# A change to a kernel

A Trainium2 kernel in Tile for eight cores. Each change is traced through the code before it is run; then its result is given, and at the end why.

## The inputs

From the reference program:

~~~python
kernel_name = 'mk_adj_resnorm_d2_adj_r2_68d674'
_drawn_inputs = setup_float32
def setup_float32(seed: int=0):
    np.random.seed(seed)
    _w = jnp.asarray
    def _rec_inputs():
        import jax
        import jax.numpy as jnp
        _gk = jax.random.key(0)
        x = -0.000929 + 1 * jax.random.normal(jax.random.fold_in(_gk, 1), (8192, 64), jnp.float32)
        _a = jax.random.bernoulli(jax.random.fold_in(_gk, 2), 0.000488281, (8192, 8192))
        _a = jnp.logical_or(_a, jnp.swapaxes(_a, -1, -2))
        _a = jnp.logical_or(_a, jnp.eye(8192, dtype=bool))
        _af = _a.astype(jnp.float32)
        adj = _af
        return (x, adj)
    x, adj = _rec_inputs()
    def _L0_gnn_setup():
        import jax, jax.numpy as jnp
        import numpy as np
        N = 8192
        D_IN = 64
        D_OUT = 64
        EDGE_P = 0.002
        key = jax.random.key(0)
        kx, ka, kw = jax.random.split(key, 3)
        X = jax.random.normal(kx, (N, D_IN), dtype=jnp.float32)
        adj = (jax.random.uniform(ka, (N, N)) < EDGE_P).astype(jnp.float32)
        W = jax.random.normal(kw, (D_OUT, 2 * D_IN), dtype=jnp.float32) * (1.0 / np.sqrt(2 * D_IN))
        return {'X': X, 'adj': adj, 'W': W}
    _L0_gnn_all = _L0_gnn_setup()
    _L0_gnn_in = {k: v for k, v in _L0_gnn_all.items() if k in ('W',)}
    del _L0_gnn_all
    def _L1_gnn_setup():
        import jax, jax.numpy as jnp
        import numpy as np
        N = 8192
        IN_C = 64
        OUT_C = 64
        key = jax.random.key(0)
        k1, k2, k3 = jax.random.split(key, 3)
        x = jax.random.normal(k1, (N, IN_C), dtype=jnp.float32)
        adj = jax.random.uniform(k2, (N, N), dtype=jnp.float32)
        scale = jnp.sqrt(6.0 / (IN_C + OUT_C))
        weight = jax.random.uniform(k3, (IN_C, OUT_C), dtype=jnp.float32, minval=-scale, maxval=scale)
        return {'x': x, 'adj': adj, 'weight': weight}
    _L1_gnn_all = _L1_gnn_setup()
    _L1_gnn_in = {k: v for k, v in _L1_gnn_all.items() if k in ('weight',)}
    del _L1_gnn_all
    return {'x': x, 'adj': adj, 'L0_gnn_W': _L0_gnn_in['W'], 'L1_gnn_weight': _L1_gnn_in['weight']}
def setup_float32(seed=0):
    import zlib
    import numpy as np
    out = dict(_drawn_inputs(seed))
    spreads = {}
    factors = {}
    for name, (base, spread) in spreads.items():
        noise = np.random.default_rng([zlib.crc32(name.encode()), seed]).standard_normal(out[name].shape)
        drawn = base * np.exp(spread * noise) if base else spread * noise
        out[name] = jnp.asarray(drawn.astype(out[name].dtype))
    for name, factor in factors.items():
        out[name] = (out[name] * factor).astype(out[name].dtype)
    return out
def setup_inputs():
    return {k: jnp.asarray(v).astype(jnp.bfloat16) for k, v in setup_float32(0).items()}
~~~

## The kernel

This version passes the check below.

~~~python
from concourse import bass, mybir
from concourse.masks import make_identity
BF = mybir.dt.bfloat16
F32 = mybir.dt.float32
ALU = mybir.AluOpType
N, D, R = 8192, 64, 8
NT = 8
NCH = 64
EPS = 1e-5
def input_shard_spec():
    return {"adj": (("core_a", "core_b", "hbm"), None)}
def kernel(tc, ins, outs):
    nc = tc.nc
    x, adj, W, Wg = ins["x"], ins["adj"], ins["L0_gnn_W"], ins["L1_gnn_weight"]
    out = outs[0]
    pid = nc.sync.partition_id()
    from contextlib import ExitStack
    with ExitStack() as st:
        big = st.enter_context(tc.sbuf_pool(name="big", bufs=1))
        work = st.enter_context(tc.sbuf_pool(name="work", bufs=3))
        psA = st.enter_context(tc.psum_pool(name="psA", bufs=2))
        psB = st.enter_context(tc.psum_pool(name="psB", bufs=1))
        xs = big.tile([128, NCH, D], BF, name="xs")
        xm = big.tile([128, NT, D], BF, name="xm")
        wsb = big.tile([D, 2 * D], BF, name="wsb")
        wg = big.tile([D, D], BF, name="wg")
        at = [big.tile([128, NCH, 128], BF, name=f"at{t}") for t in range(NT)]
        ident = big.tile([128, 128], BF, name="ident")
        ye = big.tile([128, NCH, 66], BF, name="ye")
        w1t = big.tile([D, D], BF, name="w1t")
        w2t = big.tile([D, D], BF, name="w2t")
        bd2 = big.tile([128, 128], BF, name="bd2")
        bd1 = big.tile([128, 128], BF, name="bd1")
        xw1 = big.tile([128, NT, D], F32, name="xw1")
        x1 = big.tile([128, NT, D], F32, name="x1")
        zm = big.tile([128, NT, D], BF, name="zm")
        zall = big.tile([128, R, NT, D], BF, name="zall")
        ym = big.tile([128, NT, D], BF, name="ym")
        yall = big.tile([128, R, NT, D], BF, name="yall")
        nc.scalar.dma_start(out=wsb[:], in_=W[:, :])
        nc.scalar.dma_start(out=wg[:], in_=Wg[:, :])
        nc.scalar.dma_start(out=xs[:], in_=x[:, :].rearrange("(c p) f -> p c f", p=128))
        nc.sync.dma_start(out=xm[:], in_=x[bass.ds(pid * 1024, 1024), :].rearrange("(t p) f -> p t f", p=128))
        for t in range(NT):
            nc.sync.dma_start_transpose(out=at[t][:], in_=adj[t * 128:(t + 1) * 128, :])
        epst = big.tile([128, 1], F32, name="epst")
        nc.vector.memset(epst[:], EPS)
        make_identity(nc, ident[:])
        nc.vector.memset(ye[:], 1.0)
        nc.vector.memset(bd1[:], 0.0)
        nc.vector.memset(bd2[:], 0.0)
        pw = psA.tile([128, 128], BF, name="pt")
        nc.tensor.transpose(pw[0:128, 0:D], wsb[:], ident[0:D, 0:D])
        wt = work.tile([128, D], BF, name="wt")
        nc.vector.tensor_copy(wt[:], pw[:, 0:D])
        nc.vector.tensor_copy(bd1[0:D, 0:D], wt[0:D, :])
        nc.vector.tensor_copy(bd2[D:128, D:128], wt[D:128, :])
        nc.sync.dma_start(out=bd1[D:128, D:128], in_=wt[0:D, :])
        nc.sync.dma_start(out=bd2[0:D, 0:D], in_=wt[D:128, :])
        def pair(src, k, bd):
            p1 = psA.tile([128, 128], BF, name="pt")
            nc.tensor.transpose(p1[:], src[:, 2 * k:2 * k + 2, :].rearrange("p c f -> p (c f)"), ident[:])
            s1 = work.tile([128, 128], BF, name="s1")
            nc.vector.tensor_copy(s1[:], p1[:])
            p2 = psA.tile([128, 128], F32, name="p2")
            nc.tensor.matmul(p2[:], lhsT=s1[:], rhs=bd[:], start=True, stop=True)
            return p2
        for k in range(NCH // 2):
            p2 = pair(xs, k, bd2)
            nc.scalar.copy(ye[:, 2 * k:2 * k + 2, 0:D], p2[:].rearrange("p (c f) -> p c f", c=2))
        for k in range(NT // 2):
            p2 = pair(xm, k, bd1)
            nc.scalar.copy(xw1[:, 2 * k:2 * k + 2, :], p2[:].rearrange("p (c f) -> p c f", c=2))
        def layernorm(u, dst):
            st6 = work.tile([128, 6], F32, name="st6")
            mv = work.tile([128, 2], F32, name="mv")
            nc.vector.bn_stats(st6[:], u[:])
            nc.vector.bn_aggr(mv[:], st6[:])
            rstd = work.tile([128, 1], F32, name="rstd")
            nc.scalar.activation(rstd[:], mv[:, 1:2], mybir.ActivationFunctionType.Sqrt, bias=epst[:], scale=1.0)
            nc.vector.reciprocal(rstd[:], rstd[:])
            nc.vector.tensor_scalar(dst, u[:], mv[:, 0:1], rstd[:], op0=ALU.subtract, op1=ALU.mult)
        for t in range(NT):
            pa = psB.tile([128, 66], F32, name="pa")
            for c in range(NCH):
                nc.tensor.matmul(pa[:, 0:65], lhsT=at[t][:, c, :], rhs=ye[:, c, 0:65], start=(c == 0), stop=(c == NCH - 1))
            deg = work.tile([128, 1], F32, name="deg")
            nc.vector.tensor_scalar(deg[:], pa[:, 64:65], 1.0, None, op0=ALU.max)
            rd = work.tile([128, 1], F32, name="rd")
            nc.vector.reciprocal(rd[:], deg[:])
            h = work.tile([128, D], F32, name="h")
            nc.vector.scalar_tensor_tensor(h[:], pa[:, 0:D], rd[:], xw1[:, t, :], op0=ALU.mult, op1=ALU.add)
            u = work.tile([128, D], F32, name="u")
            nc.vector.scalar_tensor_tensor(u[:], h[:], 0.0, xm[:, t, :], op0=ALU.max, op1=ALU.add)
            layernorm(u, x1[:, t, :])
            xb = work.tile([128, D], BF, name="xb")
            nc.scalar.copy(xb[:], x1[:, t, :])
            pt = psA.tile([128, 128], BF, name="pt")
            nc.tensor.transpose(pt[0:D, :], xb[:], ident[:])
            s1 = work.tile([D, 128], BF, name="s1z")
            nc.vector.tensor_copy(s1[:], pt[0:D, :])
            pz = psA.tile([128, 128], F32, name="p2")
            nc.tensor.matmul(pz[:, 0:D], lhsT=s1[:], rhs=wg[:], start=True, stop=True)
            nc.scalar.copy(zm[:, t, :], pz[:, 0:D])
        def gather(dst, src):
            with tc.collective(replica_groups=[list(range(8))], shared_outs=[dst[:]], sems=1) as cc:
                (recv,) = cc.sems
                inc = cc.remote_dma_broadcast_einops(dst[:], src[:], remote_sem=recv, repeat="R p t f -> S p R t f")
                cc.wait_inc(recv, 16, acquire=[dst[:]])
        gather(zall, zm)
        for t in range(NT):
            pa = psB.tile([128, 66], F32, name="pa")
            for c in range(NCH):
                nc.tensor.matmul(pa[:, 0:D], lhsT=at[t][:, c, :], rhs=zall[:, c // NT, c % NT, :], start=(c == 0), stop=(c == NCH - 1))
            u = work.tile([128, D], F32, name="u")
            nc.vector.tensor_tensor(u[:], pa[:, 0:D], x1[:, t, :], op=ALU.add)
            layernorm(u, ym[:, t, :])
        gather(yall, ym)
        ov = out[:, :].rearrange("(r t p) f -> p r t f", r=R, p=128)
        nc.sync.dma_start(out=ov, in_=yall[:])
~~~

## The check

Each version is built for the chip and then run in the instruction-level simulator with its race detector on. The run must end, and the outputs must be finite and agree with the reference within bounds. A version can fail by a data race, a semaphore race, a deadlock, NaN or inf, wrong values, a read of memory that it has not written, or a refusal by the build. The simulator fills memory that was never written with NaN and refuses most reads of bytes that still belong to an earlier tile. Tile gives a tile its slot at its first write; tiles of one tag take their slots in the order in which the code first writes them, while other ready work may be reordered; a deadlock over slots is found when the kernel is built.

## Change 1, to the kernel above

~~~diff
--- before.py
+++ after.py
@@ -1,120 +1,243 @@
+from contextlib import ExitStack
 from concourse import bass, mybir
 from concourse.masks import make_identity
 BF = mybir.dt.bfloat16
 F32 = mybir.dt.float32
 ALU = mybir.AluOpType
+ACTF = mybir.ActivationFunctionType
+ET = mybir.EngineType
 N, D, R = 8192, 64, 8
 NT = 8
 NCH = 64
 EPS = 1e-5
+GROUPS = [list(range(8))]
 def input_shard_spec():
-    return {"adj": (("core_a", "core_b", "hbm"), None)}
+    return {}
 def kernel(tc, ins, outs):
     nc = tc.nc
     x, adj, W, Wg = ins["x"], ins["adj"], ins["L0_gnn_W"], ins["L1_gnn_weight"]
     out = outs[0]
-    pid = nc.sync.partition_id()
-    from contextlib import ExitStack
+    pid = nc.gpsimd.partition_id()
+    pid_sp = nc.sync.partition_id()
     with ExitStack() as st:
         big = st.enter_context(tc.sbuf_pool(name="big", bufs=1))
-        work = st.enter_context(tc.sbuf_pool(name="work", bufs=3))
-        psA = st.enter_context(tc.psum_pool(name="psA", bufs=2))
-        psB = st.enter_context(tc.psum_pool(name="psB", bufs=1))
-        xs = big.tile([128, NCH, D], BF, name="xs")
-        xm = big.tile([128, NT, D], BF, name="xm")
+        shr = st.enter_context(tc.sbuf_pool(name="shr", bufs=1))
+        work = st.enter_context(tc.sbuf_pool(name="work", bufs=2))
+        stage = st.enter_context(tc.sbuf_pool(name="stage", bufs=6))
+        pT = st.enter_context(tc.psum_pool(name="pT", bufs=2))
+        pL = st.enter_context(tc.psum_pool(name="pL", bufs=2))
+        pM = st.enter_context(tc.psum_pool(name="pM", bufs=2))
+        pA = st.enter_context(tc.psum_pool(name="pA", bufs=1))
+        xs = shr.tile([128, R, NT * D], BF, name="xs", tag="s0")
+        sT = shr.tile([128, R, 4, 128], BF, name="sT", tag="s1")
         wsb = big.tile([D, 2 * D], BF, name="wsb")
         wg = big.tile([D, D], BF, name="wg")
-        at = [big.tile([128, NCH, 128], BF, name=f"at{t}") for t in range(NT)]
+        at = [big.tile([128, 32, 128, 2], BF, name=f"at{t}") for t in range(NT)]
         ident = big.tile([128, 128], BF, name="ident")
         ye = big.tile([128, NCH, 66], BF, name="ye")
-        w1t = big.tile([D, D], BF, name="w1t")
-        w2t = big.tile([D, D], BF, name="w2t")
-        bd2 = big.tile([128, 128], BF, name="bd2")
-        bd1 = big.tile([128, 128], BF, name="bd1")
+        wt = big.tile([128, 2 * D], BF, name="wt")
+        wcc = big.tile([D, D], BF, name="wcc")
+        xm = big.tile([128, NT, D], BF, name="xm")
+        sx = big.tile([128, 4, 128], BF, name="sx")
         xw1 = big.tile([128, NT, D], F32, name="xw1")
         x1 = big.tile([128, NT, D], F32, name="x1")
-        zm = big.tile([128, NT, D], BF, name="zm")
-        zall = big.tile([128, R, NT, D], BF, name="zall")
+        zm = [big.tile([128, 1, D], BF, name=f"zm{t}") for t in range(NT)]
         ym = big.tile([128, NT, D], BF, name="ym")
-        yall = big.tile([128, R, NT, D], BF, name="yall")
-        nc.scalar.dma_start(out=wsb[:], in_=W[:, :])
-        nc.scalar.dma_start(out=wg[:], in_=Wg[:, :])
-        nc.scalar.dma_start(out=xs[:], in_=x[:, :].rearrange("(c p) f -> p c f", p=128))
-        nc.sync.dma_start(out=xm[:], in_=x[bass.ds(pid * 1024, 1024), :].rearrange("(t p) f -> p t f", p=128))
-        for t in range(NT):
-            nc.sync.dma_start_transpose(out=at[t][:], in_=adj[t * 128:(t + 1) * 128, :])
         epst = big.tile([128, 1], F32, name="epst")
-        nc.vector.memset(epst[:], EPS)
-        make_identity(nc, ident[:])
-        nc.vector.memset(ye[:], 1.0)
-        nc.vector.memset(bd1[:], 0.0)
-        nc.vector.memset(bd2[:], 0.0)
-        pw = psA.tile([128, 128], BF, name="pt")
-        nc.tensor.transpose(pw[0:128, 0:D], wsb[:], ident[0:D, 0:D])
-        wt = work.tile([128, D], BF, name="wt")
-        nc.vector.tensor_copy(wt[:], pw[:, 0:D])
-        nc.vector.tensor_copy(bd1[0:D, 0:D], wt[0:D, :])
-        nc.vector.tensor_copy(bd2[D:128, D:128], wt[D:128, :])
-        nc.sync.dma_start(out=bd1[D:128, D:128], in_=wt[0:D, :])
-        nc.sync.dma_start(out=bd2[0:D, 0:D], in_=wt[D:128, :])
-        def pair(src, k, bd):
-            p1 = psA.tile([128, 128], BF, name="pt")
-            nc.tensor.transpose(p1[:], src[:, 2 * k:2 * k + 2, :].rearrange("p c f -> p (c f)"), ident[:])
-            s1 = work.tile([128, 128], BF, name="s1")
-            nc.vector.tensor_copy(s1[:], p1[:])
-            p2 = psA.tile([128, 128], F32, name="p2")
-            nc.tensor.matmul(p2[:], lhsT=s1[:], rhs=bd[:], start=True, stop=True)
-            return p2
-        for k in range(NCH // 2):
-            p2 = pair(xs, k, bd2)
-            nc.scalar.copy(ye[:, 2 * k:2 * k + 2, 0:D], p2[:].rearrange("p (c f) -> p c f", c=2))
-        for k in range(NT // 2):
-            p2 = pair(xm, k, bd1)
-            nc.scalar.copy(xw1[:, 2 * k:2 * k + 2, :], p2[:].rearrange("p (c f) -> p c f", c=2))
-        def layernorm(u, dst):
-            st6 = work.tile([128, 6], F32, name="st6")
-            mv = work.tile([128, 2], F32, name="mv")
-            nc.vector.bn_stats(st6[:], u[:])
-            nc.vector.bn_aggr(mv[:], st6[:])
-            rstd = work.tile([128, 1], F32, name="rstd")
-            nc.scalar.activation(rstd[:], mv[:, 1:2], mybir.ActivationFunctionType.Sqrt, bias=epst[:], scale=1.0)
-            nc.vector.reciprocal(rstd[:], rstd[:])
-            nc.vector.tensor_scalar(dst, u[:], mv[:, 0:1], rstd[:], op0=ALU.subtract, op1=ALU.mult)
-        for t in range(NT):
-            pa = psB.tile([128, 66], F32, name="pa")
-            for c in range(NCH):
-                nc.tensor.matmul(pa[:, 0:65], lhsT=at[t][:, c, :], rhs=ye[:, c, 0:65], start=(c == 0), stop=(c == NCH - 1))
-            deg = work.tile([128, 1], F32, name="deg")
-            nc.vector.tensor_scalar(deg[:], pa[:, 64:65], 1.0, None, op0=ALU.max)
-            rd = work.tile([128, 1], F32, name="rd")
-            nc.vector.reciprocal(rd[:], deg[:])
-            h = work.tile([128, D], F32, name="h")
-            nc.vector.scalar_tensor_tensor(h[:], pa[:, 0:D], rd[:], xw1[:, t, :], op0=ALU.mult, op1=ALU.add)
-            u = work.tile([128, D], F32, name="u")
-            nc.vector.scalar_tensor_tensor(u[:], h[:], 0.0, xm[:, t, :], op0=ALU.max, op1=ALU.add)
-            layernorm(u, x1[:, t, :])
-            xb = work.tile([128, D], BF, name="xb")
-            nc.scalar.copy(xb[:], x1[:, t, :])
-            pt = psA.tile([128, 128], BF, name="pt")
-            nc.tensor.transpose(pt[0:D, :], xb[:], ident[:])
-            s1 = work.tile([D, 128], BF, name="s1z")
-            nc.vector.tensor_copy(s1[:], pt[0:D, :])
-            pz = psA.tile([128, 128], F32, name="p2")
-            nc.tensor.matmul(pz[:, 0:D], lhsT=s1[:], rhs=wg[:], start=True, stop=True)
-            nc.scalar.copy(zm[:, t, :], pz[:, 0:D])
-        def gather(dst, src):
-            with tc.collective(replica_groups=[list(range(8))], shared_outs=[dst[:]], sems=1) as cc:
-                (recv,) = cc.sems
-                inc = cc.remote_dma_broadcast_einops(dst[:], src[:], remote_sem=recv, repeat="R p t f -> S p R t f")
-                cc.wait_inc(recv, 16, acquire=[dst[:]])
-        gather(zall, zm)
-        for t in range(NT):
-            pa = psB.tile([128, 66], F32, name="pa")
-            for c in range(NCH):
-                nc.tensor.matmul(pa[:, 0:D], lhsT=at[t][:, c, :], rhs=zall[:, c // NT, c % NT, :], start=(c == 0), stop=(c == NCH - 1))
-            u = work.tile([128, D], F32, name="u")
-            nc.vector.tensor_tensor(u[:], pa[:, 0:D], x1[:, t, :], op=ALU.add)
-            layernorm(u, ym[:, t, :])
-        gather(yall, ym)
-        ov = out[:, :].rearrange("(r t p) f -> p r t f", r=R, p=128)
-        nc.sync.dma_start(out=ov, in_=yall[:])
+        with tc.manual_schedule(engines={ET.PE, ET.SP, ET.DVE, ET.Activation}):
+            nc.sync.dma_start(out=wsb[:], in_=W[:, :])
+            nc.sync.dma_start(out=wg[:], in_=Wg[:, :])
+            xv = x[:, :].rearrange("(g r kp t) f -> r g kp (t f)", g=4, r=R, t=NT)
+            for r in range(R):
+                (nc.sync if r % 2 == 0 else nc.scalar).dma_start(out=xs[:, r, :], in_=xv[r])
+            pieces = {}
+            def rows_of(t, ib):
+                rows = adj[bass.ds(pid_sp * 256 + 2048 * ib, 256), :]
+                return rows.rearrange("(kp t) (g c) -> t g kp c", t=NT, g=4)[t]
+            def load(t, halves=1):
+                for h in range(halves):
+                    w = 2048 // halves
+                    for ib in range(4):
+                        s = stage.tile([128, w], BF, name="stg")
+                        nc.sync.dma_start(out=s[:], in_=rows_of(t, ib)[:, :, h * w:(h + 1) * w])
+                        pieces[t, h, ib] = (s, w)
+            def flip(t, ib, h=0):
+                s, w = pieces[t, h, ib]
+                nr = w // 256
+                iv = s[:].bitcast(F32).rearrange("p (r k b) -> p r b k", r=nr, b=4)
+                of = at[t][:, h * nr * 4:(h + 1) * nr * 4, :, :].rearrange("p a i two -> p a (i two)").bitcast(F32)
+                ov = of[:, :, ib * 32:(ib + 1) * 32].rearrange("p (r b) i -> p r b i", b=4)
+                nc.vector.transpose(ov, iv)
+            for t in range(NT):
+                load(t, 2 if t == NT - 1 else 1)
+            nc.vector.memset(epst[:], EPS)
+            make_identity(nc, ident[:])
+            nc.gpsimd.memset(ye[:, :, 64:66], 1.0)
+            cen = work.tile([D, D], F32, name="cen")
+            nc.vector.tensor_scalar(cen[:], ident[0:D, 0:D], 1.0 / D, None, op0=ALU.subtract)
+            pw3 = pM.tile([128, 2 * D], BF, name="pm")
+            for h in range(2):
+                for w in range(2):
+                    nc.tensor.transpose(pw3[h * D:(h + 1) * D, w * D:(w + 1) * D], wsb[:, w * D:(w + 1) * D], ident[0:D, 0:D])
+            nc.vector.tensor_copy(wt[:], pw3[:])
+            for r2 in range(R // 2):
+                pt = pT.tile([128, 8, 128], BF, name="pt")
+                for k in range(8):
+                    nc.tensor.transpose(pt[:, k, :], xs[:, r2 * 2 + k // 4, (k % 4) * 128:(k % 4 + 1) * 128], ident[:])
+                if r2 % 2 == 0:
+                    nc.vector.tensor_copy(sT[:, r2 * 2:r2 * 2 + 2, :, :].rearrange("p r q k -> p (r q) k"), pt[:])
+                else:
+                    nc.scalar.copy(sT[:, r2 * 2:r2 * 2 + 2, :, :].rearrange("p r q k -> p (r q) k"), pt[:])
+            for r in range(R):
+                py = pM.tile([128, 8, D], F32, name="pm")
+                for k in range(8):
+                    h = k % 2
+                    nc.tensor.matmul(py[:, k, :], lhsT=sT[h * D:(h + 1) * D, r, k // 2, :],
+                                     rhs=wt[h * D:(h + 1) * D, D:2 * D], start=True, stop=True)
+                if r % 2 == 0:
+                    nc.vector.tensor_copy(ye[:, r * 8:r * 8 + 8, 0:D], py[:])
+                else:
+                    nc.scalar.copy(ye[:, r * 8:r * 8 + 8, 0:D], py[:])
+            nc.gpsimd.tensor_copy(sx[:].rearrange("p q k -> p (q k)"),
+                                  sT[:].rearrange("p r q k -> p r (q k)")[:, bass.ds(pid, 1), :].rearrange("p a k -> p (a k)"))
+            nc.gpsimd.tensor_copy(xm[:].rearrange("p t f -> p (t f)"),
+                                  xs[:, bass.ds(pid, 1), :].rearrange("p a k -> p (a k)"))
+            py = pM.tile([128, 8, D], F32, name="pm")
+            for k in range(8):
+                h = k % 2
+                nc.tensor.matmul(py[:, k, :], lhsT=sx[h * D:(h + 1) * D, k // 2, :],
+                                 rhs=wt[h * D:(h + 1) * D, 0:D], start=True, stop=True)
+            nc.scalar.copy(xw1[:], py[:])
+            wf = work.tile([D, D], F32, name="wf")
+            nc.scalar.copy(wf[:], wg[:])
+            pw = pM.tile([128, 128], F32, name="pm")
+            nc.tensor.matmul(pw[0:D, 0:D], lhsT=wf[:], rhs=cen[:], start=True, stop=True)
+            wtc = work.tile([D, D], F32, name="wtc")
+            nc.scalar.copy(wtc[:], pw[0:D, 0:D])
+            pw2 = pM.tile([128, 128], F32, name="pm")
+            nc.tensor.matmul(pw2[0:D, 0:D], lhsT=wtc[:], rhs=cen[:], start=True, stop=True)
+            nc.scalar.copy(wcc[:], pw2[0:D, 0:D])
+            zall = shr.tile([128, R, NT, D], BF, name="zall", tag="s0")
+            yall = shr.tile([128, R, NT, D], BF, name="yall", tag="s1")
+            def lhs(t, r, tau):
+                return at[t][:, r * 4 + tau // 2, :, tau % 2]
+            pas, us = {}, {}
+            def l1(t, rs):
+                if t not in pas:
+                    pas[t] = pL.tile([128, 66], F32, name="pa")
+                for r in rs:
+                    for tau in range(NT):
+                        nc.tensor.matmul(pas[t][:, 0:65], lhsT=lhs(t, r, tau), rhs=ye[:, r * 8 + tau, 0:65],
+                                         start=(r == 0 and tau == 0), stop=(r == R - 1 and tau == NT - 1))
+            def postA(t):
+                pa = pas[t]
+                deg = work.tile([128, 1], F32, name="deg")
+                nc.vector.tensor_scalar(deg[:], pa[:, 64:65], 1.0, None, op0=ALU.max)
+                nc.vector.reciprocal(deg[:], deg[:])
+                h = work.tile([128, D], F32, name="h")
+                nc.vector.scalar_tensor_tensor(h[:], pa[:, 0:D], deg[:], xw1[:, t, :], op0=ALU.mult, op1=ALU.add)
+                ub = work.tile([128, D], BF, name="ub")
+                nc.vector.scalar_tensor_tensor(ub[:], h[:], 0.0, xm[:, t, :], op0=ALU.max, op1=ALU.add)
+                u = work.tile([128, D], F32, name="u")
+                nc.vector.scalar_tensor_tensor(u[:], h[:], 0.0, xm[:, t, :], op0=ALU.max, op1=ALU.add)
+                st6 = work.tile([128, 6], F32, name="st6")
+                mv = work.tile([128, 2], F32, name="mv")
+                nc.vector.bn_stats(st6[:], u[:])
+                nc.vector.bn_aggr(mv[:], st6[:])
+                rstd = work.tile([128, 1], F32, name="rstd")
+                nc.scalar.activation(rstd[:], mv[:, 1:2], ACTF.Sqrt, bias=epst[:], scale=1.0)
+                us[t] = (ub, u, mv, rstd)
+            def post_tr(t):
+                ub = us[t][0]
+                pt = pM.tile([128, 128], BF, name="pm")
+                nc.tensor.transpose(pt[0:D, :], ub[:], ident[:])
+                uT = work.tile([D, 128], BF, name="uT")
+                nc.scalar.copy(uT[:], pt[0:D, :])
+                us[t] += (uT,)
+            def post_mm(t):
+                ub, u, mv, rstd, uT = us[t]
+                pz = pM.tile([128, D], F32, name="pm")
+                nc.tensor.matmul(pz[:], lhsT=uT[:], rhs=wcc[:], start=True, stop=True)
+                us[t] += (pz,)
+            def postB(t):
+                ub, u, mv, rstd, uT, pz = us[t]
+                nc.vector.reciprocal(rstd[:], rstd[:])
+                nc.vector.tensor_scalar(zm[t][:, 0, :], pz[:], rstd[:], None, op0=ALU.mult)
+                nc.gpsimd.tensor_scalar(x1[:, t, :], u[:], mv[:, 0:1], rstd[:], op0=ALU.subtract, op1=ALU.mult)
+            acc = [pA.tile([128, 4, D], F32, name=f"acc{g}") for g in range(2)]
+            started = [False, False]
+            left = {(t, tau) for t in range(NT) for tau in range(NT)}
+            def l2(units):
+                for t, tau in units:
+                    left.remove((t, tau))
+                    g = t // 4
+                    done = not any(q[0] // 4 == g for q in left)
+                    for r in range(R):
+                        nc.tensor.matmul(acc[g][:, t % 4, :], lhsT=lhs(t, r, tau), rhs=zall[:, r, tau, :],
+                                         start=not started[g], stop=done and r == R - 1, skip_group_check=True)
+                        started[g] = True
+            def avail(tmax, taumax):
+                return sorted((q for q in left if q[0] <= tmax and q[1] <= taumax), key=lambda q: (q[1], q[0]))
+            with tc.collective(replica_groups=GROUPS, shared_outs=[zall[:], yall[:]], sems=NT + 2) as cc:
+                def send(dst, src, k):
+                    inc = cc.remote_dma_broadcast_einops(dst, src, remote_sem=cc.sems[k], repeat="R p t f -> S p R t f")
+                    cc.wait_inc(cc.sems[k], inc, acquire=[dst])
+                def send_z(t):
+                    send(zall[:, :, t:t + 1, :], zm[t][:], t)
+                for t in range(NT):
+                    last = t == NT - 1
+                    if not last:
+                        for ib in range(4):
+                            flip(t, ib)
+                            if t > 0 and ib == 1:
+                                postA(t - 1)
+                                post_tr(t - 1)
+                                post_mm(t - 1)
+                            if t > 0 and ib == 2:
+                                postB(t - 1)
+                                send_z(t - 1)
+                                l2(avail(t - 1, t - 2))
+                        l1(t, range(R))
+                    else:
+                        for h in range(2):
+                            for ib in range(4):
+                                flip(t, ib, h)
+                                if h == 0 and ib == 3:
+                                    postA(t - 1)
+                                    post_tr(t - 1)
+                                    post_mm(t - 1)
+                                if h == 1 and ib == 1:
+                                    postB(t - 1)
+                                    send_z(t - 1)
+                                    l2(avail(t - 1, t - 2))
+                            l1(t, range(4 * h, 4 * h + 4))
+                t = NT - 1
+                postA(t)
+                un = avail(t, t - 2)
+                l2(un[:2])
+                post_tr(t)
+                l2(un[2:3])
+                post_mm(t)
+                postB(t)
+                send_z(t)
+                l2(un[3:])
+                l2(avail(t, t - 1))
+                for g in range(2):
+                    l2(avail(4 * g + 3, t))
+                    v = work.tile([128, 4, D], F32, name="v")
+                    nc.vector.tensor_tensor(v[:], acc[g][:], x1[:, 4 * g:4 * g + 4, :], op=ALU.add)
+                    sq = work.tile([128, 4, D], F32, name="sq")
+                    nc.vector.tensor_tensor(sq[:], v[:], v[:], op=ALU.mult)
+                    ss = work.tile([128, 4], F32, name="ss")
+                    nc.vector.tensor_reduce(ss[:], sq[:], axis=mybir.AxisListType.X, op=ALU.add)
+                    rs = work.tile([128, 4], F32, name="rs")
+                    nc.scalar.activation(rs[:], ss[:], ACTF.Sqrt, bias=epst[:], scale=1.0 / D)
+                    nc.vector.reciprocal(rs[:], rs[:])
+                    nc.vector.tensor_tensor(ym[:, 4 * g:4 * g + 4, :], v[:], rs[:].unsqueeze(2).to_broadcast([128, 4, D]), op=ALU.mult)
+                    send(yall[:, :, 4 * g:4 * g + 4, :], ym[:, 4 * g:4 * g + 4, :], NT + g)
+            ov = out[:, :].rearrange("(g r kp t) f -> g kp r (t f)", g=4, r=R, t=NT)
+            for h in range(2):
+                for g in range(4):
+                    (nc.sync if g % 2 == 0 else nc.scalar).dma_start(
+                        out=ov[g][:, :, h * 256:(h + 1) * 256],
+                        in_=yall[32 * g:32 * g + 32, :, 4 * h:4 * h + 4, :].rearrange("p r t f -> p r (t f)"))
~~~

### Trace

1. The hunks in order.
 - `input_shard_spec` now returns `{}`, so `adj` arrives whole. `pid` is now on gpsimd and `pid_sp` on sync.
 - Pools: `shr` (tags `s0`: `xs`, then `zall`; `s1`: `sT`, then `yall`), `stage` with 6 slots, and PSUM pools `pT`, `pL`, `pM`, `pA`.
 - `at[t]` becomes `[128, 32, 128, 2]`, filled by staged loads and `nc.vector.transpose` instead of a transposing DMA.
 - PE, SP, DVE and Activation are scheduled manually, in code order.
 - `bd1`/`bd2` disappear. `wt` holds the transposed weights twice, and the x·W products become K=64 matmuls on partition halves.
 - For the product with `Wg`, the mean subtraction of layernorm 1 is folded into `wcc`. Layer 2 accumulates in `acc[0]`, `acc[1]` with `started` flags.
 - One collective has 10 semaphores: eight z sends and two y sends. Four times two output DMAs end the kernel.

2. Node order. `xv` is "(g r kp t) f -> r g kp (t f)", so row = 2048g + 256r + 8kp + t on partition 32g+kp. `rows_of` takes 256 rows at `pid_sp * 256 + 2048 * ib`, so ib plays g. For pid=7, ib=3 that is 7936..8191, inside 8192. The output view uses the same order, with h selecting t 4h..4h+3. The mapping agrees end to end.

3. Flip. A full piece is `[128, 2048]` bf16, or 1024 words of 4 bytes, viewed as r=8, k=32, b=4. Word r·128+4k+b holds columns tau=2b and 2b+1. The 32×32 transpose puts it on partition 32g+k, at `a = 4r+b`, `i = ib*32+kp`. `lhs` reads `at[t][:, r*4 + tau//2, :, tau%2]`, the same location. For t=7 the halves have w=1024, nr=4, and a runs 0..15, then 16..31; `l1` for r 0..3 follows the first half and r 4..7 the second. All reads have a writer.

4. Stage slots. There are 7·4+8 = 36 tiles over 6 slots. Can SP block? Its seventh load waits for the flip of piece 0 on DVE. Of the loads, DVE's earlier work needs only `wsb` and `xs`, which SP and Activation issue before the stage loads. No cycle appears.

5. Space. SBUF: `at` 128 KiB, `shr` 16, `stage` 24, `ye` 8.25, remaining tiles well under 20: clear of about 208. PSUM: `pT` 2, `pL` 2, `pM` 2, `acc0` and `acc1` 1 each, exactly 8 banks. `py` is 8·64·4 = 2048 bytes, one bank.

6. Shared tags. Can a peer write `zall` while `xs` is still read? `xs` is last read by the PE transposes and gpsimd's `xm` copy, and both precede `zall` in code. `shared_outs=[zall[:], yall[:]]` names both destinations to the collective, as `dst` was named before, so peers wait for its ready signal. How that signal is tied to the slot release is not printed. No line shows it missing.

7. Sends. Each `send` uses its own `cc.sems[k]`, k = 0..7 for z and 8, 9 for y, and waits for `inc` of that send. Sources `zm[t]` are separate tiles, and `ym` halves are disjoint. No semaphore has two sends.

8. Layer-2 coverage. At t=1, after `send_z(0)`, `avail(0, -1)` is empty. At t=2, `avail(1, 0)` yields (0,0) and (1,0), with z0 already waited for. In the middle, t=4, `avail(3, 2)` reads tau up to 2. At the end `un` is t=7, tau 0..5; `avail(7, 6)` takes tau 6; the loop over g takes tau 7. All 64 units are removed once.

9. Accumulation in `acc[g]`. Four column groups share one bank and `start` is set only on the first matmul there. The Trainium skill's PSUM page says a first_mm clears bits over the whole bank, and later matmuls onto clear bits overwrite. Disjoint columns with one start is the idiom it allows. This closes.

10. Algebra. `cen` is I − 1/64. `pw` is WgᵀC, and `pw2` is wtcᵀC = C·Wg·C. Then z = rstd·u·C·Wg·C has zero row mean, so v = adj·z + x1 does too, and `ss/D + EPS` is the variance. `wt[h*D.., D:2D]` is W2ᵀ, used for `ye`; `0:D` is W1ᵀ, used for `xw1`. Values hold.

11. The K=64 matmuls. The lines are `h = k % 2`, `lhsT=sT[h * D:(h + 1) * D, r, k // 2, :]`, `rhs=wt[h * D:(h + 1) * D, D:2 * D]`, output `py[:, k, :]`. For r=0: k=0 uses partitions 0..63 and writes bytes 0..255 of the bank; k=1 uses 64..127 and writes bytes 256..511 of the same bank; so on to k=7. Is each neighbour pair ordered? The operand start partition selects the row group, so these are row tiles 0 and 64. The Trainium skill's TensorE page says matmuls on distinct row groups run concurrently, starting about 4 ns apart. Its PSUM page says different row tiles may not access one bank at the same time, and that this raises a collision even for disjoint columns. Nothing stands between k=0 and k=1: both are on PE, with no intervening wait, and queue order does not separate row tiles. The passing kernel avoided this with full 128-row `bd1`/`bd2` operands, which are removed. The pattern occurs in all eight `r` trips and again for `xw1`.

12. Other tiled PE writes. The `pw3` transposes read `wsb` at partition 0 in every case and write partitions 0 or 64, which are column tiles of one row group, and the PSUM page permits those in one bank. `post_mm`, `pw` and `pw2` use only row tile 0. These do not repeat the fault.

13. Engine legality. gpsimd touches `ye`, `sx`, `xm`, `x1`, all SBUF; the PSUM reads are on DVE and Activation. `ye` columns 64..65 come from gpsimd memset, and 0..63 from the copies, before `l1`. The DMA pairs `[128, w]` with a `[4, 32, w]` view of equal element count; whether the builder accepts that form is not shown.

14. Weighing. Indexing, slots, accumulation and algebra hold. The fault found is step 11: adjacent matmuls on different row tiles write one PSUM bank with nothing ordering them, met early and on every core. The forecast is a PSUM bank conflict, with some doubt whether the detector models row tiles.

Verdict before the run: it fails with a data race (chance of passing: 35 in 100).

### Result

The version failed with a data race.

~~~text
concourse.bass_interp.WorkerRaceCondition: Worker process crashed during simulation: 1 (exit code 1), 2 (exit code 1), 3 (exit code 1), 4 (exit code 1), 5 (exit code 1), 6 (exit code 1), 7 (exit code 1), 8 (exit code 1)
Worker 1 raised bass_rust.PsumBankConflict: PSUM bank conflict (core 0): PE WRITE(pm_290) and the earlier PE WRITE(pm_290) both use PSUM bank 5, partitions 0-31, and nothing orders them: the earlier instruction is PE instruction #74 and engine PE is only synchronized with PE instructions through #56. PSUM collision: two Tensor Engine matmuls from different row tiles (stationary operands at SBUF partitions 0 and 64, tiling mode 64x128) write the same PSUM bank quadrant (partitions 0-127 and 0-127) without ordering. The PE array runs different row tiles of one tiling mode concurrently; on trn2 t [cut]
Prior Instruction I-291 :  PE Matmult out=[dt.float32@pm_290_set:[[512, 128], [1, 64]]] in=[dt.bfloat16@wt_136_set+64:[[128, 64], [1, 64]], dt.bfloat16@sT_123_set:[[4096, 64], [1, 128]]] start_tensor_calc=True stop_tensor_calc=True tile_size=(64, 128) tile_position=(0, 0) ldweights=False  layer=timed_kernel
Current Instruction I-292 :  PE Matmult out=[dt.float32@pm_290_set+64:[[512, 128], [1, 64]]] in=[dt.bfloat16@wt_136_set+8256:[[128, 64], [1, 64]], dt.bfloat16@sT_123_set+262144:[[4096, 64], [1, 128]]] start_tensor_calc=True stop_tensor_calc=True tile_size=(64, 128) tile_position=(64, 0) ldweights=False  layer=timed_kernel
Prior Instruction Traceback:
File "kernel.py", line 95, in kernel
nc.tensor.matmul(py[:, k, :], lhsT=sT[h * D:(h + 1) * D, r, k // 2, :],
Current Instruction Traceback:
File "kernel.py", line 95, in tile_own_a501bc561be
~~~

## Trying a fix

Step 11 found this. Bank 5 holds `pm_290`, the first `py`; instructions I-291 and I-292 are k=0 and k=1, row tiles 0 and 64. This repair gives each row tile its own PSUM tile, in the `r` loop and for `xw1`.

~~~diff
--- before.py
+++ after.py
@@ -90,23 +90,27 @@
                     nc.scalar.copy(sT[:, r2 * 2:r2 * 2 + 2, :, :].rearrange("p r q k -> p (r q) k"), pt[:])
             for r in range(R):
-                py = pM.tile([128, 8, D], F32, name="pm")
+                ph = [pM.tile([128, 4, D], F32, name="pm") for _ in range(2)]
+                yv = ye[:, r * 8:r * 8 + 8, 0:D].rearrange("p (q h) f -> p q h f", h=2)
                 for k in range(8):
                     h = k % 2
-                    nc.tensor.matmul(py[:, k, :], lhsT=sT[h * D:(h + 1) * D, r, k // 2, :],
+                    nc.tensor.matmul(ph[h][:, k // 2, :], lhsT=sT[h * D:(h + 1) * D, r, k // 2, :],
                                      rhs=wt[h * D:(h + 1) * D, D:2 * D], start=True, stop=True)
-                if r % 2 == 0:
-                    nc.vector.tensor_copy(ye[:, r * 8:r * 8 + 8, 0:D], py[:])
-                else:
-                    nc.scalar.copy(ye[:, r * 8:r * 8 + 8, 0:D], py[:])
+                for h in range(2):
+                    if r % 2 == 0:
+                        nc.vector.tensor_copy(yv[:, :, h, :], ph[h][:])
+                    else:
+                        nc.scalar.copy(yv[:, :, h, :], ph[h][:])
             nc.gpsimd.tensor_copy(sx[:].rearrange("p q k -> p (q k)"),
                                   sT[:].rearrange("p r q k -> p r (q k)")[:, bass.ds(pid, 1), :].rearrange("p a k -> p (a k)"))
             nc.gpsimd.tensor_copy(xm[:].rearrange("p t f -> p (t f)"),
                                   xs[:, bass.ds(pid, 1), :].rearrange("p a k -> p (a k)"))
-            py = pM.tile([128, 8, D], F32, name="pm")
+            ph = [pM.tile([128, 4, D], F32, name="pm") for _ in range(2)]
+            xwv = xw1[:].rearrange("p (q h) f -> p q h f", h=2)
             for k in range(8):
                 h = k % 2
-                nc.tensor.matmul(py[:, k, :], lhsT=sx[h * D:(h + 1) * D, k // 2, :],
+                nc.tensor.matmul(ph[h][:, k // 2, :], lhsT=sx[h * D:(h + 1) * D, k // 2, :],
                                  rhs=wt[h * D:(h + 1) * D, 0:D], start=True, stop=True)
-            nc.scalar.copy(xw1[:], py[:])
+            for h in range(2):
+                nc.scalar.copy(xwv[:, :, h, :], ph[h][:])
             wf = work.tile([D, D], F32, name="wf")
             nc.scalar.copy(wf[:], wg[:])
~~~

Each bank now receives one row tile until its copy has read it, and the next tile in that slot waits for that copy. The two halves take exactly the two `pm` slots, so the total stays at 8 banks; the copies put k = 2q+h back in place. All 64 `ye` blocks and 8 `xw1` blocks remain covered. The first stop came early, so a later fault, perhaps in the shared slots or sends, may still show. Chance of passing: 69 in 100.

The patched version passed the check.

The run confirms that the patch is enough for this check; the patched version was not run on a chip. It cures the fault: the two row tiles no longer share a bank while both are in flight. One `r` trip now takes both `pm` slots, so the next trip's matmuls wait for these copies. The `xw1` hunk was not tested alone.

## Why change 1 failed

The rule is in the message and on the Trainium skill's PSUM page: different row tiles of one tiling mode may not write one bank quadrant at once, disjoint columns included, and queue order does not separate them. Before the change, `bd1` and `bd2` made every x·W product contract over all 128 partitions, and the matmul with `wg` and the transpose of `wsb`, which use 64, both start at partition 0. So rows 0 and 64 never met in a bank as two row tiles.

The fault is real on trn2: the skill reports error 1004 from four fp32 columns per matmul, and these write 64; at one or two columns the sums were silently wrong.

The trace in hindsight. The forecast was right, and step 11 decided it.

Steps 7 and 8 are false on one point that did not affect the forecast: a send does not wait for `inc`, and z0 is not "already waited for" before the layer-2 matmuls. `cc.wait_inc` only declares the count and holds no engine. The later reads of the buffers in `acquire=[dst]` do wait, here the `l2` matmuls on `zall` and the output DMAs on `yall`.

Step 6 and the DMA shape question in step 13 rested on lines not printed. The patched version keeps both unchanged, so its pass settles them for this check. The failing run settles step 14's doubt: the detector does model row tiles. The `xw1` loop, which step 11 named as a second site, is repaired the same way; its own conflict was not run.

To carry over. To check when matmuls contract over part of the partitions and start at different ones, as the K=64 halves do here: whether two from different row tiles of one tiling mode write the same PSUM bank and quadrant with no wait or explicit drain that orders them; disjoint columns and PE queue order do not protect them.
